# A change to a kernel

A Trainium2 kernel in raw Bass. Each change is traced through the code before it is run; then its result is given, and at the end why.

## The inputs

The reference program's inputs, by name, type and shape:

~~~text
x: float32 [16, 512, 128]
adj: float32 [512, 512]
L0_gnn_Wg0: float32 [128, 128]
L0_gnn_bg0: float32 [128]
L0_gnn_Wg1: float32 [128, 128]
L0_gnn_bg1: float32 [128]
L0_gnn_Wih: float32 [4, 512, 128]
L0_gnn_Whh: float32 [4, 512, 128]
L0_gnn_bih: float32 [4, 512]
L0_gnn_bhh: float32 [4, 512]
L1_gnn_alpha_train: float32 [512]
L1_gnn_w: float32 [128, 128]
L1_gnn_d: float32 [128]
L1_gnn_fc_in_w: float32 [128, 128]
L1_gnn_fc_in_b: float32 [128]
L2_gnn_W1: float32 [128, 128]
L2_gnn_b1: float32 [128]
L2_gnn_W2: float32 [128, 128]
L2_gnn_b2: float32 [128]
L3_gnn_W_lin: float32 [128, 128]
L3_gnn_W_val: float32 [128, 128]
L3_gnn_a: float32 [4, 32]
L3_gnn_W_out: float32 [128, 128]
L3_gnn_src: int32 [256]
L3_gnn_dst: int32 [256]
~~~

## The kernel

This version passes the check below. Parts that the changes do not touch are left out, as marked.

~~~python
from contextlib import ExitStack
import concourse.bass as bass
from concourse import mybir
F32 = mybir.dt.float32
I32 = mybir.dt.int32
ALU = mybir.AluOpType
ACT = mybir.ActivationFunctionType
AX = mybir.AxisListType
ds = bass.ds
P = 128
N = 512
C = N // P
B = 16
D = 128
TINY = 1e-30
HOUSE = N - 2
class Link:
    def __init__(self, eng, sem, lag=0):
        self.eng, self.sem, self.lag, self.n = eng, sem, lag, 0
# ... lines 20 to 24 left out
    def start(self, ins):
        self.n += 1
        ins.then_inc(self.sem, 1)
    def wait(self, back=0):
# ... lines 29 to 40 left out
def take(eng, sem, n=1):
# ... lines 42 to 48 left out
    def sem(name):
        return ctx.enter_context(nc.semaphore(name))
    return sb, ps, sem
def laplacian(nc, k, adj, x):
    with ExitStack() as ctx:
        sb, ps, sem = allocators(nc, ctx)
# ... lines 55 to 67 left out
        pool_link = sem("lap_pool_link")
        block = ctx.enter_context(nc.Block())
        @block.sync
        def _(sp):
            sp.dma_start(k.adj[:], adj.rearrange("(c p) m -> p c m", p=P)).then_inc(adj_loaded, 16)
            for c in range(C):
                sp.dma_start(k.x[:, c], x[:, c * P:(c + 1) * P, :].rearrange("b p d -> p b d")).then_inc(k.x_loaded, 16)
        @block.gpsimd
        def _(pool):
            link = Link(pool, pool_link)
            link(pool.memset(k.ones[:], 1.0))
            pool.affine_select(out=k.ident[:], in_=k.ones[:], compare_op=ALU.is_equal, fill=0.0, base=0,
                               pattern=[[-1, P]], channel_multiplier=1).then_inc(consts, 1)
            pool.iota(k.iota[:], pattern=[[1, N]], base=0, channel_multiplier=0,
                      allow_small_or_imprecise_dtypes=True).then_inc(consts, 1)
            pool.iota(k.node[:], pattern=[[P, C]], base=0, channel_multiplier=1,
                      allow_small_or_imprecise_dtypes=True).then_inc(consts, 1)
        @block.tensor
        def _(pe):
            pe.wait_ge(adj_loaded, 16)
            pe.wait_ge(consts, 3)
            for c in range(C):
                if c >= 2:
                    pe.wait_ge(turn_used, c - 1)
                for r in range(C):
                    last = pe.transpose(turned[:, c % 2, r * P:(r + 1) * P],
                                        k.adj[:, r, c * P:(c + 1) * P], k.ident[:])
                last.then_inc(turn_ready, 1)
            pe.wait_ge(diag_ready, C)
            for c in range(C):
                last = pe.matmul(dinv_row[:, c * P:(c + 1) * P], k.ones[:], dsel[:, c, :], start=True, stop=True)
            last.then_inc(row_ready, 1)
        @block.scalar
        def _(act):
            act.wait_ge(deg_ready, 1)
            act.activation(sums[:, 5, :], sums[:, 4, :], ACT.Sqrt).then_inc(root_ready, 1)
        @block.vector
        def _(dve):
            link = Link(dve, dve_link)
# ... lines 107 to 119 left out
            link(dve.tensor_tensor(deg, deg, diag, ALU.subtract))
            link(dve.tensor_scalar(good, deg, 0.0, None, ALU.is_gt))
            link(dve.tensor_tensor(deg, deg, good, ALU.mult))
            link(dve.tensor_tensor(deg, deg, good, ALU.subtract))
# ... lines 124 to 140 left out
            for c in range(C):
                here = k.neg[:, c, c * P:(c + 1) * P]
                link(dve.scalar_tensor_tensor(out=here, in0=k.ident[:], scalar=tmp[:, c:c + 1], in1=here,
                                              op0=ALU.mult, op1=ALU.add))
NB = 32
DELTA = 2.0 ** -50
def tridiagonal(nc, k):
    with ExitStack() as ctx:
        sb, ps, sem = allocators(nc, ctx)
        BF16 = mybir.dt.bfloat16
        PARTS = 3
# ... lines 152 to 154 left out
        below = sb("below", [P, C, N])
        first = sb("first", [P, C, N])
        vwv = sb("vwv", [P, C, NB + 3, 4])
        x_parts = sb("x_parts", [P, C, PARTS], BF16)
        x_rest = sb("x_rest", [P, C])
# ... lines 160 to 165 left out
        corr_ae = sb("corr_ae", [P, 2, C])
        v_y_ae = sb("v_y_ae", [P, 2, C, PARTS + 1])
        y = sb("y", [P, C])
        inv_mask = sb("inv_mask", [P, C])
        vt_half = sb("vt_half", [P, C])
        v = sb("v", [P, C])
        x_scaled = sb("x_scaled", [P, C])
        y_scaled = sb("y_scaled", [P, C])
        side = sb("side", [P, C])
# ... lines 175 to 177 left out
        tiny = sb("tiny", [P, 1])
        off_panel = sb("off_panel", [P, NB])
# ... lines 180 to 187 left out
        set_up = sem("set_up")
        dve_did = sem("tri_dve_did")
        opened = sem("panel_opened")
        norm_ready = sem("norm_ready2")
        coef_ready = sem("coef_ready")
        row_ready = sem("row_ready2")
        product_ready = sem("product_ready")
        dot_ready = sem("dot_ready")
        root_ready = sem("root_ready2")
        e_ready = sem("e_ready")
        column_ready = sem("column_ready")
        vt_ready = sem("vt_ready")
        half_ready = sem("half_ready")
        turned_ready = sem("turned_ready")
        sides_ready = sem("sides_ready")
        change_ready = sem("change_ready")
# ... lines 204 to 209 stand in the diff
        panels = [(p, p * NB, min(NB, HOUSE - p * NB), p * NB // P) for p in range(N // NB)]
        pos = {}
        def window(c, start, steps):
# ... lines 213 to 228 stand in the diff
            def mark(ins, *name):
                did[0] += 1
                ins.then_inc(dve_did, 1)
                pos[name] = did[0]
            def after(*name):
                dve.wait_ge(dve_did, pos[name])
            def after_all():
                dve.wait_ge(dve_did, did[0])
            dve.wait_ge(set_up, 5)
            mark(dve.memset(vwv[:], 0.0), "clear")
            mark(dve.memset(v_y_ae[:], 0.0), "clear")
            mark(dve.tensor_scalar(A[:], k.neg[:], -1.0, None, ALU.mult), "A")
            after("clear")
            mark(dve.tensor_copy(vwv[:, :, 0, 2], first[:, :, 0]), "e", 0)
            after("A")
            mark(dve.tensor_tensor(y_scaled[:], A[:, :, 0], below[:, :, 0], ALU.mult), "x masked")
            after("x masked")
            mark(dve.scalar_tensor_tensor(out=vwv[:, :, 0, 1], in0=vwv[:, :, 0, 2], scalar=DELTA, in1=y_scaled[:],
                                          op0=ALU.mult, op1=ALU.add), "x", 0)
            mark(dve.scalar_tensor_tensor(out=x_parts[:, :, 0], in0=vwv[:, :, 0, 2], scalar=DELTA, in1=y_scaled[:],
                                          op0=ALU.mult, op1=ALU.add), "x0")
            after("x0")
            mark(dve.tensor_tensor(xx[:], vwv[:, :, 0, 1:3].rearrange("p c t -> p t c"),
                                   vwv[:, :, 0, 1].unsqueeze(1).broadcast_to([P, 2, C]), ALU.mult), "xx")
            mark(dve.tensor_tensor(x_rest[:], vwv[:, :, 0, 1], x_parts[:, :, 0], ALU.subtract), "x_rest")
            mark(dve.tensor_tensor(x_parts[:, :, 1], vwv[:, :, 0, 1], x_parts[:, :, 0], ALU.subtract), "x1")
            after("x1")
            mark(dve.tensor_tensor(x_parts[:, :, 2], x_rest[:], x_parts[:, :, 1], ALU.subtract), "x2", 0)
            mark(dve.tensor_reduce(xx_sum[:], xx[:], AX.X, ALU.add), "xx", 0)
            after_all()
            dve.sem_clear(dve_did)
            did[0] = 0
            dve.nop().then_inc(opened, 1)
            def split(p, c0):
# ... lines 263 to 265 left out
                n_casts = sum(2 * (C - pc0) for pp, _, _, pc0 in panels if pp < p and pc0 < C - 1)
                for i, r in enumerate(range(c0, C)):
                    dve.wait_ge(cast_ready, n_casts + i + 1)
                    mark(dve.tensor_tensor(rest[:, r, o:N], A[:, r, o:N], parts[:, 0, r, o:N], ALU.subtract), "rest", p, r)
                for i, r in enumerate(range(c0, C)):
                    dve.wait_ge(cast_ready, n_casts + (C - c0) + i + 1)
                    mark(dve.tensor_tensor(parts[:, 2, r, o:N], rest[:, r, o:N], parts[:, 1, r, o:N], ALU.subtract),
                         "split", p)
            def step(j, row, c0, last):
                n = C - c0
                here, there = j % 2, 1 - j % 2
                x, e = vwv[:, c0:C, here, 1], vwv[:, c0:C, here, 2]
                x_next, e_next = vwv[:, c0:C, there, 1], vwv[:, c0:C, there, 2]
                s, alpha = norm_of(n)[:, 0:1], norm_of(n)[:, 1:2]
                nb, h = off_panel[:, j:j + 1], tau_panel[:, j:j + 1]
                mask = below[:, c0:C, row + 1]
                corr, ae = corr_ae[:, 0, c0:C], corr_ae[:, 1, c0:C]
                w = vwv[:, c0:C, 2 + j, 1]
                def scaled(out, by):
                    return dve.tensor_tensor(out.rearrange("p c (j t) -> p c j t", t=2), vwv[:, c0:C, 2:2 + j, 0:2],
                                             by.rearrange("p (j t) -> p j t", t=2).unsqueeze(1).broadcast_to([P, n, j, 2]),
# ... lines 287 to 293 left out
                mark(dve.tensor_scalar(sgn, alpha, 0.0, 0.5, ALU.is_ge, ALU.subtract), "sgn")
# ... lines 295 to 297 left out
                after("q")
                mark(dve.scalar_tensor_tensor(out=q2, in0=q, scalar=s, in1=root[:], op0=ALU.mult, op1=ALU.add), "q2")
                if j:
                    after("prod_e")
                else:
                    dve.wait_ge(panel_kept, row // NB)
                mark(dve.tensor_reduce(ae, prod_e[:, c0:C, 0:1 + 2 * j], AX.X, ALU.add), "ae", row)
                after("q2")
                mark(dve.tensor_tensor(nb, q2, sgn, ALU.mult), "nb")
                after("nb")
                mark(dve.scalar_tensor_tensor(out=h, in0=nb, scalar=alpha, in1=s, op0=ALU.mult, op1=ALU.add), "h")
                mark(dve.scalar_tensor_tensor(out=v[:, c0:C], in0=e, scalar=nb, in1=x, op0=ALU.mult, op1=ALU.add), "v")
                dve.wait_ge(e_ready, row + 1)
                mark(dve.reciprocal(inv_nb, nb), "inv_nb")
                after("h")
                mark(dve.reciprocal(tau, h), "tau", row)
                if j:
                    dve.wait_ge(coef_ready, row - row // NB)
                    mark(scaled(prod[:, c0:C, 0:2 * j], coef[:, 0:2 * j]), "prod")
                    after("prod")
                    mark(dve.tensor_reduce(corr, prod[:, c0:C, 0:2 * j], AX.X, ALU.add), "corr")
                else:
                    mark(dve.memset(corr, 0.0), "corr")
                after("corr")
                if n > 1:
                    mark(dve.tensor_tensor(v_y_ae[:, :, c0:C, PARTS], corr_ae[:, :, c0:C],
                                           v[:, c0:C].unsqueeze(1).broadcast_to([P, 2, n]), ALU.mult), "v_corr_ae")
                    dve.wait_ge(product_ready, row + 1)
                    mark(dve.tensor_tensor(v_y_ae[:, 0, c0:C, 0:PARTS], product[:, c0:C, :],
                                           v[:, c0:C].unsqueeze(2).broadcast_to([P, n, PARTS]), ALU.mult), "v_y")
                    mark(dve.tensor_reduce(y[:, c0:C], product[:, c0:C, :], AX.X, ALU.add), "y_base")
                    after("v_y")
                    mark(dve.tensor_reduce(pp_sum[:], v_y_ae[:, :, c0:C, :].rearrange("p t c i -> p t (c i)"), AX.X, ALU.add),
                         "pp", row)
# ... lines 332 to 351 stand in the diff
                after("y_kept")
# ... lines 353 to 358 stand in the diff
                mark(dve.scalar_tensor_tensor(out=k2, in0=nb, scalar=v2, in1=v1, op0=ALU.mult, op1=ALU.add), "k2")
                if n >= 3:
# ... lines 361 to 382 stand in the diff
                    after("on_pairs")
                    mark(dve.tensor_reduce(on_pairs_sum[:, 0:2 * j + 2], on_pairs[:, c0:C, 0:2 * j + 2].rearrange("p c f -> p f c"),
                                           AX.X, ALU.add), "on_pairs", row + 1)
            changed = 0
            for p, base, steps, c0 in panels:
                o = c0 * P
                if p == 0:
                    split(0, 0)
                for j in range(steps):
                    step(j, base + j, c0, j == steps - 1)
# ... lines 393 to 398 stand in the diff
                dve.nop().then_inc(opened, 1)
                for r in range(c0, C):
                    changed += 1
                    dve.wait_ge(change_ready, changed)
                    mark(dve.tensor_tensor(A[:, r, o:N], A[:, r, o:N], change[:, r, o:N], ALU.add), "changed", p + 1, r)
                if p + 1 < len(panels):
                    split(p + 1, panels[p + 1][3])
            after_all()
            for c in range(C):
                mark(dve.tensor_tensor(first[:, c, 0:P], A[:, c, c * P:(c + 1) * P], k.ident[:], ALU.mult), "diag")
            after("diag")
            mark(dve.tensor_scalar(first[:, 0, P:2 * P], k.ident[:], A[:, C - 1, N - 2:N - 1], None, ALU.mult), "last")
            after("last")
            dve.nop().then_inc(set_up, 1)
            dve.wait_ge(set_up, 7)
            dve.wait_ge(panel_kept, len(panels))
# ... lines 415 to 420 stand in the diff
                n = C - c0
                if n >= 3:
                    pe.matmul(norm_of(n), k.ones[:], xx_sum[:], start=True, stop=True).then_inc(norm_ready, 1)
                    return
                for c in range(c0, C):
                    last = pe.matmul(norm_of(n), vwv[:, c, j % 2, 1:2].broadcast_to([P, P]), vwv[:, c, j % 2, 1:3],
                                     start=(c == c0), stop=(c == C - 1))
                last.then_inc(norm_ready, 1)
            def coefs(j, c0):
                if c0 == C - 1:
                    pe.matmul(coef[:, 0:2 * j].rearrange("p (j t) -> p j t", t=2), vwv[:, c0, j % 2, 1:2].broadcast_to([P, P]),
                              vwv[:, c0, 2:2 + j, 1:3], start=True, stop=True).then_inc(coef_ready, 1)
                else:
                    pe.matmul(coef[:, 0:2 * j], k.ones[:], on_pairs_sum[:, 0:2 * j], start=True, stop=True)\
                        .then_inc(coef_ready, 1)
            def row_of(row, j, c0):
                c = (row + 1) // P
                pe.matmul(row_e[:, 0:2 * j].rearrange("p (j t) -> p j t", t=2), vwv[:, c, j % 2, 2:3].broadcast_to([P, P]),
                          vwv[:, c, 2:2 + j, 1:3], start=True, stop=True).then_inc(row_ready, 1)
            def products(c0):
                if c0 == C - 1:
                    last = pe.matmul(product[:, c0, 0:1], A[:, c0, c0 * P:N], vwv[:, c0, x_slot, 1:2],
                                     start=True, stop=True)
                else:
                    for r in range(c0, C):
                        for c in range(c0, C):
                            for i in range(PARTS):
                                last = pe.matmul(product[:, r, 0:PARTS], parts[:, i, c, r * P:(r + 1) * P], x_parts[:, c, :],
# ... lines 449 to 451 left out
            pe.wait_ge(opened, 1)
            for p, base, steps, c0 in panels:
                n = C - c0
                for j in range(steps):
                    row = base + j
                    x_slot = j % 2
                    if row:
                        pe.wait_ge(e_ready, row)
                        pe.wait_ge(vt_ready, row)
                    if n <= 2:
                        if j:
                            pe.wait_ge(dve_did, pos["x", row])
                        norm(j, c0)
                    if j:
                        pe.wait_ge(dve_did, pos["w", row - 1])
                        row_of(row, j, c0)
                    if n >= 3:
                        if j:
                            pe.wait_ge(dve_did, pos["xx", row])
                        norm(j, c0)
                        if j:
                            pe.wait_ge(dve_did, pos["on_pairs", row])
# ... lines 474 to 481 stand in the diff
                            pe.wait_ge(dve_did, pos["on_pairs", row])
                        coefs(j, c0)
                    if n > 1:
                        pe.wait_ge(dve_did, pos["pp", row])
                        pe.matmul(totals[:, 0:2], k.ones[:], pp_sum[:], start=True, stop=True).then_inc(dot_ready, 1)
                    else:
                        pe.wait_ge(dve_did, pos["pp", row])
                        pe.matmul(totals[:, 0:2], v[:, c0:C].broadcast_to([P, P]), corr_ae[:, :, c0], start=True, stop=True)\
                            .then_inc(dot_ready, 1)
                o = c0 * P
                pe.wait_ge(vt_ready, base + steps)
                pe.wait_ge(dve_did, pos["w", base + steps - 1])
                for i in range(2):
                    for c in range(c0, C):
                        last = pe.transpose(change[0:4 * steps, i, c * P:(c + 1) * P], window(c, i, steps), k.ident[:])
                last.then_inc(turned_ready, 1)
                pe.wait_ge(sides_ready, 2 * (p + 1))
                for r in range(c0, C):
                    pe.matmul(change[:, r, o:N], vw_t[0:4 * steps, r * P:(r + 1) * P], wv_t[0:4 * steps, o:N],
                              start=True, stop=True).then_inc(change_ready, 1)
                pe.wait_ge(opened, p + 2)
            pe.wait_ge(set_up, 6)
            for c in range(C):
                pe.matmul(change[:, 0, c * P:(c + 1) * P], k.ones[:], first[:, c, 0:P], start=True, stop=True)
            pe.matmul(change[:, 1, 0:P], k.ones[:], first[:, 0, P:2 * P], start=True, stop=True).then_inc(set_up, 1)
        @block.scalar
        def _(act):
            def casts(p, c0, where):
# ... lines 510 to 512 left out
                for r in range(c0, C):
                    if p:
                        act.wait_ge(dve_did, pos["changed", p, r])
                    act.copy(parts[:, 0, r, o:N], A[:, r, o:N]).then_inc(cast_ready, 1)
                for r in range(c0, C):
                    act.wait_ge(dve_did, pos["rest", p, r])
                    act.copy(parts[:, 1, r, o:N], rest[:, r, o:N]).then_inc(cast_ready, 1)
            act.wait_ge(set_up, 5)
            act.wait_ge(opened, 1)
            for p, base, steps, c0 in panels:
                n = C - c0
                casts(p, c0, None)
                for j in range(steps):
                    row = base + j
                    if j == 0:
                        if n == 1:
                            act.wait_ge(dve_did, pos["changed", p, C - 1])
                        act.copy(prod_e[:, c0:C, 0], A[:, c0:C, row + 1]).then_inc(column_ready, 1)
                    act.wait_ge(norm_ready, row + 1)
                    act.activation(root[:], norm_of(n)[:, 0:1], ACT.Sqrt, bias=tiny[:]).then_inc(root_ready, 1)
                    act.copy(vwv[:, c0:C, 1 - j % 2, 2], first[:, c0:C, row + 1]).then_inc(e_ready, 1)
                    act.wait_ge(dve_did, pos["tau", row])
                    act.activation(vwv[:, c0:C, 2 + j, 0:3:2], v[:, c0:C].unsqueeze(2).broadcast_to([P, n, 2]), ACT.Copy,
                                   scale=tau).then_inc(vt_ready, 1)
                    act.wait_ge(vt_ready, row + 1)
                    act.activation(vt_half[:, c0:C], vwv[:, c0:C, 2 + j, 0], ACT.Copy, scale=0.5).then_inc(half_ready, 1)
                    if j + 1 < steps:
                        act.wait_ge(dve_did, pos["ae", row])
                        act.copy(prod_e[:, c0:C, 0], A[:, c0:C, row + 2]).then_inc(column_ready, 1)
                act.wait_ge(turned_ready, p + 1)
                act.copy(wv_t[0:4 * steps, c0 * P:N], change[0:4 * steps, 1, c0 * P:N]).then_inc(sides_ready, 1)
                act.activation(k.off[:, base:base + steps], off_panel[:, 0:steps], ACT.Copy, scale=-1.0)
                act.copy(k.tau[:, base:base + steps], tau_panel[:, 0:steps])
                act.copy(k.refl[:, c0:C, base:base + steps], vwv[:, c0:C, 2:2 + steps, 0])
                act.wait_ge(opened, p + 2)
                act.drain().then_inc(panel_kept, 1)
ROUNDS = 4
CUTS = 15
BLOCK = 8
SPLITS = (N // 32, N // 16, N // 8, N // 4, N // 2)
def eigenvalues(nc, k):
    L = C * CUTS
# ... lines 555 to 557 left out
    with ExitStack() as ctx:
        sb, ps, sem = allocators(nc, ctx)
# ... lines 560 to 564 left out
        steps = sb("steps", [P, CUTS])
# ... lines 566 to 578 left out
        whole = sb("whole", [P, 1])
# ... lines 580 to 597 left out
        set_up = sem("eig_set_up")
        dve_link = sem("eig_dve_link")
        block = ctx.enter_context(nc.Block())
        flat = cut[:].rearrange("p g j -> p (g j)")
        @block.scalar
        def _(act):
            act.nop().then_inc(poly_free, 2)
            with act.Fori(0, (1 + ROUNDS) * H // BLOCK // 2) as _:
                for b in range(2):
                    take(act, poly_full)
                    take(act, sign_free)
                    act.activation(sign[:, b], poly[:, b, :, 1:BLOCK + 2, :], ACT.Sign).then_inc(sign_full, 1)
                    act.drain().then_inc(poly_free, 1)
                    take(act, both_full)
                    take(act, agree_free)
                    act.activation(agree[:], both[:, :, 0:BLOCK * L], ACT.Abs).then_inc(agree_full, 1)
        @block.tensor
        def _(pe):
            pe.nop().then_inc(sign_free, 2)
            pe.nop().then_inc(agree_free, 1)
            pe.wait_ge(set_up, 2)
            def rows_of(b, way, s):
                return sign[:, b, way, s:s + BLOCK, :].rearrange("p s l -> p (s l)")
            def sweep():
                take(pe, total_clear)
                pe.matmul(total[:], identb[:], zero[:], start=True, stop=True, skip_group_check=True)
                with pe.Fori(0, H // BLOCK // 2) as _:
                    for b in range(2):
                        take(pe, sign_full)
                        for way in range(2):
                            here = both[:, way, 0:BLOCK * L]
                            pe.matmul(here, identb[:], rows_of(b, way, 0), start=True, stop=False)
                            last = pe.matmul(here, identb[:], rows_of(b, way, 1), start=False, stop=True)
# ... lines 631 to 648 left out
        def _(dve):
            link = Link(dve, dve_link)
            dve.memset(zero[:], 0.0).then_inc(set_up, 1)
            dve.tensor_copy(identb[:], k.ident[:]).then_inc(set_up, 1)
# ... lines 653 to 655 left out
            for way, src in ((0, k.off[:, 0:H - 1]), (1, k.off[:, H:N - 1][:, ::-1])):
# ... lines 657 to 659 left out
            link(magnitude(dve, k.work[:], k.off[:]))
# ... lines 661 to 663 left out
            link(dve.tensor_scalar(bound[:], bound[:], TINY, None, ALU.add))
# ... lines 665 to 671 left out
            link(dve.tensor_scalar(whole[:], k.node[:, 0:1], float(L), None, ALU.mult))
            link(dve.tensor_scalar(number[:], k.iota[:, 1:L + 1], whole[:], None, ALU.add))
# ... lines 674 to 677 left out
            pair = Link(dve, dve_link, lag=1)
            def sweep():
# ... lines 680 to 682 left out
                for i in range(H // BLOCK // 4):
                    for turn in range(4):
                        b = turn % 2
                        for s in range(BLOCK):
                            row = i * (4 * BLOCK) + (turn * BLOCK + s)
                            last = s == BLOCK - 1
                            for way in range(2):
                                pair(dve.scalar_tensor_tensor(out=term[:, way, :], in0=flat, scalar=rows[:, way, row:row + 1],
                                                              in1=poly[:, b, way, s + 1, :], op0=ALU.subtract, op1=ALU.mult))
# ... lines 692 to 694 left out
                            for way in range(2):
                                pair(dve.scalar_tensor_tensor(out=poly[:, b, way, s + 2, :], in0=poly[:, b, way, s, :],
                                                              scalar=off2[:, way, row:row + 1], in1=term[:, way, :],
                                                              op0=ALU.mult, op1=ALU.subtract))
                                if last and way == 0:
                                    pair(dve.tensor_tensor(size[:], size2[:, :, 0, :], size2[:, :, 1, :], ALU.max))
                                elif last:
# ... lines 702 to 706 left out
                        pair.now(dve.tensor_tensor(poly[:, 1 - b, :, 0:2, :], newest,
                                                   size[:].bitcast(F32).unsqueeze(2).broadcast_to([P, 2, 2, L]), ALU.mult))
                    pair.restart()
                p0, p1, r0, r1 = (poly[:, 0, way, s, :] for way in range(2) for s in range(2))
                e = k.off[:, H - 1:H]
# ... lines 712 to 715 left out
                link(dve.tensor_tensor(m[0], m[0], m[1], ALU.subtract))
# ... lines 717 to 720 left out
                link(dve.tensor_tensor(m[0], m[0], m[3], ALU.subtract))
# ... lines 722 to 738 left out
            with dve.Fori(0, ROUNDS) as _:
                link(dve.tensor_scalar(width[:], width[:], 1.0 / (CUTS + 1), None, ALU.mult))
                link(dve.tensor_scalar(steps[:], k.iota[:, 1:CUTS + 1], width[:], None, ALU.mult))
                link(dve.tensor_tensor(cut[:], steps[:].unsqueeze(1).broadcast_to([P, C, CUTS]),
                                       k.lam[:].unsqueeze(2).broadcast_to([P, C, CUTS]), ALU.add))
                link.restart()
                sweep()
                link(dve.tensor_tensor(fewer[:], count[:].rearrange("p (g j) -> p g j", g=C),
                                       need[:].unsqueeze(2).broadcast_to([P, C, CUTS]), ALU.is_ge))
# ... lines 748 to 754 left out
def diffusion_terms(nc, k):
    dt = 1.0 / STEPS
    from math import comb
    with ExitStack() as ctx:
        sb, ps, sem = allocators(nc, ctx)
# ... lines 760 to 771 left out
        block = ctx.enter_context(nc.Block())
        ready = [0]
        @block.vector
        def _(dve):
            link = Link(dve, dve_link)
            dve.wait_ge(sig, 1)
            link(dve.tensor_scalar(half[:], half[:], 0.5 * dt, None, ALU.mult))
            link(dve.tensor_tensor(S[:], k.adj_t[:], half[:].unsqueeze(1).broadcast_to([P, C, N]), ALU.mult))
            link(dve.tensor_scalar(keep[:], half[:], -1.0, 1.0 - dt, ALU.mult, ALU.add))
            for c in range(C):
                here = slice(c * P, (c + 1) * P)
                link(dve.tensor_tensor(keep[:, here], keep[:, here], k.ident[:], ALU.mult))
                link(dve.tensor_tensor(S[:, c, here], S[:, c, here], keep[:, here], ALU.add))
# ... lines 785 to 810 left out
        def _(act):
            act.activation(half[:], k.alpha[:], ACT.Sigmoid).then_inc(sig, 1)
        @block.tensor
        def _(pe):
            pe.wait_ge(dve_link, ready[1])
            pe.matmul(bank[:, 0, 0:D], k.sq_t[:, 0, :], scaled[:], start=True, stop=True).then_inc(pe_done, 1)
            for j in range(2, STEPS + 1):
                pe.wait_ge(dve_link, ready[j])
                pe.matmul(bank[:, j % 2, 0:D], W[:], power[:, j - 1, :], start=True, stop=True).then_inc(pe_done, 1)
            pe.wait_ge(dve_link, ready[STEPS + 2])
            for i in range(STEPS + 1):
                pe.matmul(bank[:, 2 + i // 4, (i % 4) * D:(i % 4 + 1) * D], k.w[:, 4, :], pi[:, i, :], start=True, stop=True)
                last = pe.matmul(bank[0:1, 5 + i // 4, (i % 4) * D:(i % 4 + 1) * D], k.cols[:, 33:34], pi[:, i, :],
                                 start=True, stop=True)
            last.then_inc(pe_done, 1)
def vectors_and_diffusion(nc, k):
    with ExitStack() as ctx:
        sb, ps, sem = allocators(nc, ctx)
# ... lines 829 to 840 left out
        gam, mask = k.adj, k.u
# ... lines 842 to 851 left out
        block = ctx.enter_context(nc.Block())
        @block.gpsimd
        def _(pool):
            pool.wait_ge(top_ready, 1)
            pool.partition_all_reduce(one[:, 1:2], one[:, 0:1], P, bass.bass_isa.ReduceOp.max).then_inc(tops_ready, 1)
# ... lines 857 to 885 left out
        def _(pe):
            for n, step in enumerate(ORDER):
                kind, i = step[0], step[1]
                here = bank[:, n % 8, :]
                first = max(n - 7, needed(step) + 1)
                if first > 0:
                    pe.wait_ge(free, first)
                if kind == "turn":
                    for c in range(C):
                        last = pe.transpose(here[:, c * P:(c + 1) * P], k.S[:, c, i * P:(i + 1) * P], k.ident[:])
                elif kind in ("square", "cube"):
                    right = k.S if kind == "square" else S2
                    for c in range(C):
                        last = pe.matmul(here, S_rows[:, c, i * P:(i + 1) * P], right[:, c, :], start=(c == 0),
                                         stop=(c == C - 1))
                elif kind in ("once", "twice"):
                    by = k.S if kind == "once" else S2
                    for c in range(C):
                        last = pe.matmul(here, k.x[:, c, i, :], by[:, c, :], start=(c == 0), stop=(c == C - 1))
                elif kind == "sum":
                    by = S2 if i else k.S
                    for c in range(C):
                        last = pe.matmul(here[0:1, :], k.ones[:, 0:1], by[:, c, :], start=(c == 0), stop=(c == C - 1))
                elif kind == "bias":
                    for nt in range(C):
                        there = here[:, nt * D:(nt + 1) * D]
                        for j in range(3):
                            left = sums[0:1, j - 1, nt * P:(nt + 1) * P] if j else k.ones[0:1, :]
                            last = pe.matmul(there, left, k.r[:, 3 * i + j, :], start=(j == 0), stop=(j == 2 and i == 2))
                        if i < 2:
                            for c in range(C):
                                last = pe.matmul(there, S3[:, c, nt * P:(nt + 1) * P], bias[:, (i + 1) % 2, c, :],
                                                 start=False, stop=(c == C - 1))
                else:
                    q, g, nt = step
                    def ahead(c):
                        return pe.matmul(here, S3[:, c, nt * P:(nt + 1) * P],
                                         held(q, g + 1, c).rearrange("p b d -> p (b d)"), start=(c == 0),
                                         stop=(c == C - 1 and g == 1))
                    if g < 2:
                        pe.wait_ge(free, max(first, place[q, g + 1, 0] + 1))
                        ahead(0)
                    for b in range(4):
                        for j in range(3):
                            last = pe.matmul(here[:, b * D:(b + 1) * D], turned(q * 4 + b, j)[:, nt * P:(nt + 1) * P],
# ... lines 931 to 940 left out
        def _(act):
            for n, step in enumerate(ORDER):
                kind, i = step[0], step[1]
                here = bank[:, n % 8, :]
# ... lines 945 to 954 left out
                elif kind == "sum":
                    to, here = sums[:, i, :], here[0:1, :]
                elif kind == "bias":
                    to = bias[:, i % 2, :, :].rearrange("p c d -> p (c d)")
                else:
                    q, g, nt = step
                    to, here = held(q, g, nt), here.rearrange("p (b d) -> p b d", d=D)
                act.copy(to, here).then_inc(free, 1)
        @block.vector
        def _(dve):
# ... lines 965 to 1025 left out
            tol, se, ae = one[:, 2:3], one[:, 3:4], one[:, 4:5]
# ... lines 1027 to 1074 left out
def back_transform(nc, k):
    LEVELS = 7
    with ExitStack() as ctx:
        sb, ps, sem = allocators(nc, ctx)
# ... lines 1079 to 1091 left out
        block = ctx.enter_context(nc.Block())
        @block.gpsimd
        def _(pool):
            pool.affine_select(out=upper[:], in_=k.ones[:], compare_op=ALU.is_gt, fill=0.0, base=0,
                               pattern=[[1, P]], channel_multiplier=-1).then_inc(consts, 1)
# ... lines 1097 to 1193 left out
def load(nc, k, ins):
    with ExitStack() as ctx:
        sb, ps, sem = allocators(nc, ctx)
# ... lines 1197 to 1204 left out
        pool_link = sem("load_pool_link")
        vec = sem("vectors_loaded")
        block = ctx.enter_context(nc.Block())
        @block.sync
        def _(sp):
            sp.wait_ge(k.x_loaded, 16 * C)
        @block.scalar
        def _(act):
            def get(to, name, view):
                act.dma_start(to, view(ins[name])).then_inc(loaded, 16)
            get(wih[:], "L0_gnn_Wih", lambda w: w.rearrange("s (g r) d -> r (s g) d", r=P))
            get(whh[:], "L0_gnn_Whh", lambda w: w.rearrange("s (g r) d -> r (s g) d", r=P))
            for i, name in enumerate(("L1_gnn_w", "L3_gnn_W_lin", "L3_gnn_W_val", "L3_gnn_W_out")):
                get(square[:, i, :], name, lambda w: w)
            for i, name in enumerate(("L0_gnn_Wg0", "L0_gnn_Wg1", "L2_gnn_W1", "L2_gnn_W2", "L1_gnn_fc_in_w")):
                get(k.w[:, i, :], name, lambda w: w)
            act.wait_ge(loaded, 16 * 11)
        @block.gpsimd
        def _(pool):
            pool.dma_start(stack[0:16, :], ins["L0_gnn_bih"].rearrange("s (g r) -> (s g) r", r=P)).then_inc(vec, 16)
            pool.dma_start(stack[16:32, :], ins["L0_gnn_bhh"].rearrange("s (g r) -> (s g) r", r=P)).then_inc(vec, 16)
            for i, name in enumerate(("L2_gnn_b1", "L1_gnn_fc_in_b", "L1_gnn_d")):
                pool.dma_start(stack[32 + i:33 + i, :], ins[name].rearrange("(o r) -> o r", o=1)).then_inc(vec, 16)
            pool.dma_start(stack[35:36, :], ins["L3_gnn_a"].rearrange("(o h) j -> o (h j)", o=1)).then_inc(vec, 16)
            for i, name in enumerate(("L0_gnn_bg0", "L0_gnn_bg1", "L2_gnn_b2")):
                pool.dma_start(k.rows[:, i, :], ins[name].rearrange("(o r) -> o r", o=1)).then_inc(vec, 16)
            pool.dma_start(k.alpha[:], ins["L1_gnn_alpha_train"].rearrange("(o n) -> o n", o=1)
                           .broadcast_to([P, N])).then_inc(vec, 16)
            for i, name in enumerate(("L3_gnn_src", "L3_gnn_dst")):
                pool.dma_start(k.edge_row[:, i, :], ins[name].rearrange("(o e) -> o e", o=1)
                               .broadcast_to([P, E])).then_inc(vec, 16)
            pool.wait_ge(vec, 16 * 12)
            pool.nop().then_inc(pool_link, 1)
        @block.tensor
        def _(pe):
            pe.wait_ge(loaded, 16 * 11)
            pe.wait_ge(pool_link, 1)
            for j, src in enumerate((wih, whh)):
                if j:
                    pe.wait_ge(used, 1)
                for s in range(4):
                    for g in range(4):
                        last = pe.transpose(area[:, s, g * P:(g + 1) * P], src[:, s * 4 + g, :], k.ident[:])
                last.then_inc(turned, 1)
            pe.wait_ge(used, 2)
            for i in range(4):
                pe.transpose(area[:, 0, i * P:(i + 1) * P], square[:, i, :], k.ident[:])
            pe.transpose(area[:, 1, 0:36], stack[0:36, :], k.ident[0:36, 0:36]).then_inc(turned, 1)
        @block.vector
        def _(dve):
            for j, to in enumerate((k.wih_t, k.whh_t)):
                dve.wait_ge(turned, j + 1)
                dve.tensor_copy(to[:], area[:].rearrange("p s (g r) -> p (s g) r", r=P)).then_inc(used, 1)
            dve.wait_ge(turned, 3)
            dve.tensor_copy(k.sq_t[:], area[:, 0, :].rearrange("p (i m) -> p i m", m=P)).then_inc(used, 1)
            dve.tensor_copy(k.cols[:], area[:, 1, 0:36]).then_inc(used, 1)
            dve.wait_ge(used, 4)
            dve.tensor_tensor(k.gate_bias[:], k.cols[:, 0:16], k.cols[:, 16:32], ALU.add).then_inc(used, 1)
            dve.wait_ge(used, 5)
def graph_conv(nc, k):
    with ExitStack() as ctx:
        sb, ps, sem = allocators(nc, ctx)
# ... lines 1267 to 1275 left out
        block = ctx.enter_context(nc.Block())
# ... lines 1277 to 1316 left out
        def _(dve):
            dve.wait_ge(ready[3], 1)
            dve.tensor_copy(bias[:], bank[3][:, 0, 0:D]).then_inc(bias_ready, 1)
            dve.tensor_copy(rowsum[:], bank[3][0:1, 1, :])
            dve.drain().then_inc(done[1], 1)
            dve.wait_ge(bias_ready, 1)
            for i in range(B + 2):
                if i < B:
                    dve.wait_ge(ready[0], i + 1)
                    if i >= 2:
                        dve.wait_ge(ready[1], i - 1)
                    dve.tensor_copy(spread[:, i % 2, :], bank[0][:, i % 2, :]).then_inc(done[0], 1)
                b = i - 2
                if 0 <= b:
                    dve.wait_ge(ready[2], b + 1)
                    if b >= 2:
                        dve.wait_ge(ready[3], b)
                    dve.tensor_tensor(mixed[:, b % 2, :, :], bank[2][:, b % 2, :].rearrange("p (c d) -> p c d", d=D),
                                      bias[:].unsqueeze(1).broadcast_to([P, C, D]), ALU.add).then_inc(done[2], 1)
        @block.scalar
        def _(act):
            for i in range(B + 3):
                b = i - 1
                if 0 <= b < B:
                    act.wait_ge(ready[1], b + 1)
                    if b >= 2:
                        act.wait_ge(ready[2], b - 1)
                    act.activation(hidden[:, b % 2, :], bank[1][:, b % 2, :], ACT.Relu).then_inc(done[1], 1)
                b = i - 3
                if 0 <= b < B:
                    act.wait_ge(ready[3], b + 2)
                    act.activation(k.h[:, b, :], bank[3][:, b % 2, :], ACT.Relu).then_inc(done[3], 1)
def lstms(nc, k):
    with ExitStack() as ctx:
        sb, ps, sem = allocators(nc, ctx)
# ... lines 1352 to 1364 left out
        block = ctx.enter_context(nc.Block())
# ... lines 1366 to 1447 left out
        _, ps, sem = allocators(nc, ctx)
# ... lines 1449 to 1451 left out
        block = ctx.enter_context(nc.Block())
        @block.tensor
        def _(pe):
            for b in range(B):
                if b >= 4:
                    pe.wait_ge(used, b - 3)
                for c in range(C):
                    last = pe.transpose(bank[:, b % 4, c * P:(c + 1) * P], k.h[:, b, c * P:(c + 1) * P], k.ident[:])
                last.then_inc(ready, 1)
        @block.vector
        def _(dve):
            for b in range(B):
                dve.wait_ge(ready, b + 1)
                xb = k.x[:, :, b, :]
                dve.tensor_tensor(xb, xb, bank[:, b % 4, :].rearrange("p (c d) -> p c d", d=D), ALU.add)\
                    .then_inc(used, 1)
def layer_norm(nc, k, tag, out=None):
    R = C * B
    with ExitStack() as ctx:
        sb, _, sem = allocators(nc, ctx)
# ... lines 1472 to 1481 left out
        block = ctx.enter_context(nc.Block())
        @block.scalar
        def _(act):
            for c in range(C):
                act.wait_ge(centred, c + 1)
                act.activation(sq[:, c], k.x[:, c], ACT.Square).then_inc(squared, 1)
            act.wait_ge(var_ready, 1)
            act.activation(root[:], var[:], ACT.Sqrt).then_inc(root_ready, 1)
        @block.vector
        def _(dve):
            link = Link(dve, dve_link)
            per = lambda t, c: t[:, c * B:(c + 1) * B]
            for c in range(C):
                link(dve.tensor_reduce(per(mean, c), k.x[:, c], AX.X, ALU.add))
                link(dve.tensor_scalar(per(mean, c), per(mean, c), 1.0 / D, None, ALU.mult))
                dve.tensor_tensor(k.x[:, c], k.x[:, c], per(mean, c).unsqueeze(2).broadcast_to([P, B, D]),
                                  ALU.subtract).then_inc(centred, 1)
            for c in range(C):
                dve.wait_ge(squared, c + 1)
                link(dve.tensor_reduce(per(var, c), sq[:, c], AX.X, ALU.add))
            dve.tensor_scalar(var[:], var[:], 1.0 / D, 1e-5, ALU.mult, ALU.add).then_inc(var_ready, 1)
            dve.wait_ge(root_ready, 1)
            link(dve.reciprocal(root[:], root[:]))
            for c in range(C):
                link(dve.tensor_tensor(k.x[:, c], k.x[:, c], per(root, c).unsqueeze(2).broadcast_to([P, B, D]),
                                       ALU.mult))
        @block.sync
        def _(sp):
            if out is not None:
                for c in range(C):
                    sp.wait_ge(dve_link, 3 * C + 2 + c)
                    sp.dma_start(out[:, c * P:(c + 1) * P, :].rearrange("b p d -> p b d"), k.x[:, c]).then_inc(stored, 16)
                sp.wait_ge(stored, 16 * C)
def turn_x(nc, k):
    with ExitStack() as ctx:
        _, ps, sem = allocators(nc, ctx)
# ... lines 1518 to 1521 left out
        block = ctx.enter_context(nc.Block())
        @block.tensor
        def _(pe):
            for b in range(B):
                if b >= 4:
                    pe.wait_ge((used_dve, used_act)[b % 2], (b - 4) // 2 + 1)
                for c in range(C):
                    last = pe.transpose(bank[:, b % 4, c * P:(c + 1) * P], k.x[:, c, b, :], k.ident[:])
                last.then_inc(ready, 1)
        @block.vector
        def _(dve):
            for b in range(0, B, 2):
                dve.wait_ge(ready, b + 1)
                dve.tensor_copy(k.h[:, b, :], bank[:, b % 4, :]).then_inc(used_dve, 1)
        @block.scalar
        def _(act):
            for b in range(1, B, 2):
                act.wait_ge(ready, b + 1)
                act.copy(k.h[:, b, :], bank[:, b % 4, :]).then_inc(used_act, 1)
def spectral(nc, k):
    with ExitStack() as ctx:
        sb, ps, sem = allocators(nc, ctx)
# ... lines 1544 to 1552 left out
        block = ctx.enter_context(nc.Block())
# ... lines 1554 to 1591 left out
        def _(dve):
# ... lines 1593 to 1595 left out
            for i in range(B + 2):
# ... lines 1597 to 1602 left out
                if 0 <= b:
                    dve.wait_ge(ready[2], b + 1)
                    dve.tensor_tensor(res[:, :, b, :], bank[2][:, b % 2, :].rearrange("p (c d) -> p c d", d=D),
                                      bias[:].unsqueeze(1).broadcast_to([P, C, D]), ALU.add).then_inc(done[2], 1)
# ... lines 1607 to 1613 left out
        def _(act):
            for b in range(B):
                act.wait_ge(ready[1], b + 1)
                if b >= 2:
                    act.wait_ge(ready[2], b - 1)
                act.activation(hid[:, b % 2, :], bank[1][:, b % 2, :], ACT.Relu, bias=k.cols[:, 32:33])\
                    .then_inc(done[1], 1)
E = 256
HEADS = 4
EC = E // P
def attention(nc, k):
    DH = D // HEADS
    with ExitStack() as ctx:
        sb, ps, sem = allocators(nc, ctx)
# ... lines 1628 to 1637 left out
        mask = sb("amask", [P, EC, E])
# ... lines 1639 to 1658 left out
        block = ctx.enter_context(nc.Block())
        @block.gpsimd
        def _(pool):
            pool.memset(a_cols[:], 0.0).then_inc(pool_done, 1)
# ... lines 1663 to 1753 left out
        def _(act):
            act.wait_ge(to_act, 1)
            act.activation(log_row[:], tmp[:, 0, :], ACT.Ln).then_inc(act_done, 1)
            act.wait_ge(to_act, 2)
            act.activation(score[:], top[:], ACT.Exp).then_inc(act_done, 1)
        @block.vector
        def _(dve):
# ... lines 1761 to 1779 left out
            for h in range(HEADS):
                here = slice(h * DH, (h + 1) * DH)
# ... lines 1782 to 1862 left out
        sb, _, sem = allocators(nc, ctx)
# ... lines 1864 to 1886 left out
            k.refl = sb("refl", [P, C, N])
            k.tau = sb("tau", [P, N])
            k.off = sb("off", [P, N])
# ... lines 1890 to 1933 left out
~~~

## The check

Each version is built for the chip and then run in the instruction-level simulator with its race detector on. The run must end, and the outputs must be finite and agree with the reference within bounds. A version can fail by a data race, a semaphore race, a deadlock, NaN or inf, wrong values, a read of memory that it has not written, or a refusal by the build. The simulator fills memory that was never written with NaN and refuses most reads of bytes that still belong to an earlier tile.

## Change 1, to the kernel above

~~~diff
--- before.py
+++ after.py
@@ -204,6 +204,9 @@
         cast_ready = sem("cast_ready")
         panel_kept = sem("panel_kept")
         pool_link = sem("tri_pool_link")
+        scaled_ready = sem("x_scaled_ready")
+        side_ready = sem("side_ready")
+        parts_ready = sem("x_parts_ready")
         block = ctx.enter_context(nc.Block())
         q, q2, sgn, inv_nb, tau, k2 = (sc[:, i:i + 1] for i in range(6))
         v1, v2 = totals[:, 0:1], totals[:, 1:2]
@@ -213,16 +216,6 @@
             return vwv[:, c].rearrange("p j t -> p (j t)")[:, 8 + start:8 + start + 4 * steps]
         def norm_of(n):
             return totals[:, 2:4] if n >= 3 else change[:, 0, 0:2]
-        @block.gpsimd
-        def _(pool):
-            link = Link(pool, pool_link)
-            link(pool.memset(below[:], 1.0))
-            link(pool.affine_select(out=first[:], in_=below[:], compare_op=ALU.is_equal, fill=0.0, base=-1,
-                                    pattern=[[P, C], [-1, N]], channel_multiplier=1))
-            pool.affine_select(out=below[:], in_=below[:], compare_op=ALU.is_gt, fill=0.0, base=0,
-                               pattern=[[P, C], [-1, N]], channel_multiplier=1).then_inc(set_up, 1)
-            for t, value in ((k.refl, 0.0), (k.tau, 0.0), (k.off, 0.0), (tiny, TINY * 1e-6)):
-                pool.memset(t[:], value).then_inc(set_up, 1)
         @block.vector
         def _(dve):
             did = [0]
@@ -332,20 +325,16 @@
                 else:
                     dve.wait_ge(product_ready, row + 1)
                     mark(dve.tensor_tensor(corr, product[:, c0, 0:1], corr, ALU.add), "pp", row)
-                mark(dve.tensor_scalar(inv_mask[:, c0:C], mask, inv_nb, None, ALU.mult), "inv_mask")
                 if n > 1:
                     after("y_base")
-                    mark(dve.tensor_tensor(y[:, c0:C], y[:, c0:C], corr, ALU.add), "y")
+                    mark(dve.tensor_tensor(y[:, c0:C], y[:, c0:C], corr, ALU.add), "whole", row)
                     whole = y[:, c0:C]
                 else:
                     whole = corr
-                after("inv_mask")
-                mark(dve.scalar_tensor_tensor(out=x_scaled[:, c0:C], in0=x, scalar=tau, in1=inv_mask[:, c0:C], op0=ALU.mult,
-                                              op1=ALU.mult), "x_scaled")
-                if n > 1:
-                    after("y")
-                mark(dve.tensor_tensor(y_scaled[:, c0:C], whole, inv_mask[:, c0:C], ALU.mult), "y_scaled")
-                mark(dve.scalar_tensor_tensor(out=side[:, c0:C], in0=ae, scalar=nb, in1=whole, op0=ALU.mult, op1=ALU.add), "side")
+                    pos["whole", row] = pos["pp", row]
+                after("whole", row)
+                mark(dve.scalar_tensor_tensor(out=y_scaled[:, c0:C], in0=whole, scalar=inv_nb, in1=mask, op0=ALU.mult,
+                                              op1=ALU.mult), "y_scaled")
                 after("y_scaled")
                 mark(dve.scalar_tensor_tensor(out=y_scaled[:, c0:C], in0=e_next, scalar=-DELTA, in1=y_scaled[:, c0:C],
                                               op0=ALU.mult, op1=ALU.add), "y_kept")
@@ -353,6 +342,7 @@
                 def next_x(out):
                     return dve.scalar_tensor_tensor(out=out, in0=x_scaled[:, c0:C], scalar=v1, in1=y_scaled[:, c0:C],
                                                     op0=ALU.mult, op1=ALU.subtract)
+                dve.wait_ge(scaled_ready, row + 1)
                 dve.wait_ge(dot_ready, row + 1)
                 mark(next_x(x_next), "x", row + 1)
                 dve.wait_ge(half_ready, row + 1)
@@ -361,22 +351,17 @@
                     after("x", row + 1)
                     mark(dve.tensor_tensor(xx[:, :, c0:C], vwv[:, c0:C, there, 1:3].rearrange("p c t -> p t c"),
                                            x_next.unsqueeze(1).broadcast_to([P, 2, n]), ALU.mult), "xx")
+                dve.wait_ge(side_ready, row + 1)
                 after("k2")
                 mark(dve.scalar_tensor_tensor(out=w, in0=vt_half[:, c0:C], scalar=k2, in1=side[:, c0:C], op0=ALU.mult,
                                               op1=ALU.subtract), "w", row)
                 if n > 1:
-                    mark(next_x(x_parts[:, c0:C, 0]), "x0")
+                    mark(next_x(x_parts[:, c0:C, 0]), "x0", row + 1)
                 if n >= 3:
                     after("xx")
                     mark(dve.tensor_reduce(xx_sum[:], xx[:, :, c0:C], AX.X, ALU.add), "xx", row + 1)
-                if n > 1:
-                    after("x0")
-                    mark(dve.tensor_tensor(x_parts[:, c0:C, 1], x_next, x_parts[:, c0:C, 0], ALU.subtract), "x1")
-                    mark(dve.tensor_tensor(x_rest[:, c0:C], x_next, x_parts[:, c0:C, 0], ALU.subtract), "x_rest")
-                    after("x_rest")
-                    mark(dve.tensor_tensor(x_parts[:, c0:C, 2], x_rest[:, c0:C], x_parts[:, c0:C, 1], ALU.subtract),
-                         "x2", row + 1)
                 if n > 1 and not last:
+                    after("w", row)
                     mark(dve.tensor_tensor(on_pairs[:, c0:C, 0:2 * j + 2].rearrange("p c (j t) -> p c j t", t=2),
                                            vwv[:, c0:C, 2:3 + j, 1:3],
                                            x_next.unsqueeze(2).unsqueeze(3).broadcast_to([P, n, j + 1, 2]), ALU.mult), "on_pairs")
@@ -393,6 +378,8 @@
                 dve.wait_ge(turned_ready, p + 1)
                 dve.wait_ge(half_ready, base + steps)
                 dve.tensor_copy(vw_t[0:4 * steps, o:N], change[0:4 * steps, 0, o:N]).then_inc(sides_ready, 1)
+                if c0 < C - 1:
+                    dve.wait_ge(parts_ready, base + steps)
                 after_all()
                 dve.sem_clear(dve_did)
                 did[0] = 0
@@ -415,6 +402,37 @@
             mark(dve.tensor_copy(k.diag[:], change[:, 0, :]), "diag")
             mark(dve.tensor_copy(k.off[:, N - 2:N - 1], change[:, 1, P - 1:P]), "off")
             after_all()
+        @block.gpsimd
+        def _(pool):
+            link = Link(pool, pool_link)
+            link(pool.memset(below[:], 1.0))
+            link(pool.affine_select(out=first[:], in_=below[:], compare_op=ALU.is_equal, fill=0.0, base=-1,
+                                    pattern=[[P, C], [-1, N]], channel_multiplier=1))
+            pool.affine_select(out=below[:], in_=below[:], compare_op=ALU.is_gt, fill=0.0, base=0,
+                               pattern=[[P, C], [-1, N]], channel_multiplier=1).then_inc(set_up, 1)
+            for t, value in ((k.refl, 0.0), (k.tau, 0.0), (k.off, 0.0), (tiny, TINY * 1e-6)):
+                pool.memset(t[:], value).then_inc(set_up, 1)
+            pool.wait_ge(opened, 1)
+            for p, base, steps, c0 in panels:
+                n = C - c0
+                for j in range(steps):
+                    row = base + j
+                    here, there = j % 2, 1 - j % 2
+                    x, x_next = vwv[:, c0:C, here, 1], vwv[:, c0:C, there, 1]
+                    nb, whole = off_panel[:, j:j + 1], (y[:, c0:C] if n > 1 else corr_ae[:, 0, c0:C])
+                    pool.wait_ge(dve_did, pos["tau", row])
+                    link(pool.tensor_scalar(x_scaled[:, c0:C], x, tau, inv_nb, ALU.mult, ALU.mult))
+                    pool.tensor_tensor(x_scaled[:, c0:C], x_scaled[:, c0:C], below[:, c0:C, row + 1], ALU.mult)\
+                        .then_inc(scaled_ready, 1)
+                    link(pool.tensor_tensor(side[:, c0:C], corr_ae[:, 1, c0:C], nb.broadcast_to([P, n]), ALU.mult))
+                    pool.wait_ge(dve_did, pos["whole", row])
+                    pool.tensor_tensor(side[:, c0:C], side[:, c0:C], whole, ALU.add).then_inc(side_ready, 1)
+                    if n > 1:
+                        pool.wait_ge(dve_did, pos["x0", row + 1])
+                        link.start(pool.tensor_tensor(x_parts[:, c0:C, 1], x_next, x_parts[:, c0:C, 0], ALU.subtract))
+                        link(pool.tensor_tensor(x_rest[:, c0:C], x_next, x_parts[:, c0:C, 0], ALU.subtract))
+                        pool.tensor_tensor(x_parts[:, c0:C, 2], x_rest[:, c0:C], x_parts[:, c0:C, 1], ALU.subtract)\
+                            .then_inc(parts_ready, 1)
         @block.tensor
         def _(pe):
             def norm(j, c0):
@@ -474,8 +492,8 @@
                             coefs(j, c0)
                     if j == 0:
                         pe.wait_ge(dve_did, pos["split", p] if n > 1 else pos["changed", p, C - 1])
-                    elif n > 1:
-                        pe.wait_ge(dve_did, pos["x2", row])
+                    if n > 1 and row:
+                        pe.wait_ge(parts_ready, row)
                     products(c0)
                     if j and n <= 2:
                         if n == 2:
~~~

### Trace

1. Hunks in diff order.
   - Three semaphores are added: `scaled_ready`, `side_ready`, `parts_ready`.
   - The Pool block moves below the vector block, set-up text unchanged.
   - In `step`, DVE loses `inv_mask`, `x_scaled` and `side`. Mark "y" becomes ("whole", row), and `y_scaled` is rebuilt as whole·inv_nb·mask.
   - DVE gains waits on `scaled_ready` and `side_ready` at row+1. Mark "x0" is keyed by row+1. The `x_parts` 1 and 2 and `x_rest` writes leave DVE, and `after("w", row)` is added.
   - At panel end, `parts_ready` is awaited when c0 < C-1, ahead of `dve.sem_clear(dve_did)`.
   - Pool gains a loop over all panels and steps, writing `x_scaled`, `side`, `x_parts` 1 and 2 and `x_rest`.
   - PE replaces its "x2" wait by `pe.wait_ge(parts_ready, row)`.

2. Does every name in `pos` exist when Pool's block is traced? That block now follows the vector block. "tau", row is marked in `step`. "whole", row is marked for n > 1 and set from "pp" otherwise. "x0", row+1 is marked for n > 1. No key is missing, and this explains the move.

3. Are Pool's operands legal? `x_scaled`, `side`, `x_parts`, `x_rest`, `y`, `corr_ae` and `below` come from `sb(...)`; `vwv` too. `whole` is `y` for n > 1 and `corr_ae[:, 0, c0:C]` for n = 1, so Pool never touches PSUM, which the Trainium skill's PSUM page forbids it. `tau` and `inv_nb` are slices of `sc`, whose allocation is left out; ACT uses `tau` as a scale and, before the change, DVE used both as scalars, and both share one tensor and so one dtype. `nb.broadcast_to([P, n])` is a zero-step read. Nothing illegal shows.

4. Row 0 on Pool. It waits `opened` ≥ 1, then `dve_did` ≥ pos["tau", 0]. "ae", "nb" and "inv_nb" are marked before "tau", so their counts are included. `x_scaled` is made by a `link` call and then multiplied by the mask; Link's call body is left out, but the set-up relies on the same form for a dependent pair. `side` is started from `ae` and `nb`, then pos["whole", 0] orders `y`. pos["x0", 1] comes after "x", 1, so `x_next` and part 0 are both present for the subtractions. `link.start` followed by `link` leaves the pair outstanding before the third subtraction, as the counts in Link suggest.

5. Is anything overwritten while Pool still reads it, within one panel?
   - `inv_nb` and `tau` of row 1 are written after DVE passed `scaled_ready` ≥ 1.
   - `ae` and `y` of row 1 are written after `side_ready` ≥ 1.
   - The next write of `x_parts` 0 follows `product_ready`, and PE reached those products only through `parts_ready`.
   - Pool's next `x_scaled` write waits on "tau" of the next row, which DVE marks after its last `next_x`. Pool's next `x_rest` write waits on a later "x0".

   A middle row such as 17 repeats this with the slots swapped. Inside a panel the hand-offs hold.

6. PE at row 1 and row 32: `parts_ready` ≥ 1 and ≥ 32. Pool gives one increment per row with n > 1, so rows 0 to 31 give 32 and the counts agree. Row 0 uses DVE's initial parts, finished before `opened` ≥ 1. Panels with n = 1 need no parts.

7. `after("w", row)` before "on_pairs": the mark ("w", row) is made just above, so the wait can be met. That pairing reads slot 2+j, which w fills.

8. The panel boundary. `dve_did` is cleared by DVE after each panel:
   `after_all()`, `dve.sem_clear(dve_did)`, `did[0] = 0`, then `dve.nop().then_inc(opened, 1)`.
   Which engines wait on `dve_did`, and what holds each across the clear? PE ends each panel with `pe.wait_ge(opened, p + 2)`. ACT has `act.wait_ge(opened, p + 2)`. Pool's only such line is `pool.wait_ge(opened, 1)`, before the loop. There is none inside `for p, base, steps, c0 in panels`.

9. Numbers for panel 0 into panel 1. A step with n = 4 makes a little over 20 printed marks, plus those left out, so after 32 steps `dve_did` stands at several hundred. In panel 1 the count restarts: 4 "changed" marks, 8 from the split, then the few marks before "tau". pos["tau", 32] is therefore a few tens. After row 31 Pool issues its last subtraction (`parts_ready` reaches 32) and goes straight to `pool.wait_ge(dve_did, pos["tau", 32])`. With the old count still at several hundred, panel 0's increments satisfy it.

10. Could the new `parts_ready` wait close this? `dve.wait_ge(parts_ready, base + steps)` makes DVE wait for Pool's row 31, so Pool's panel 0 waits precede the clear. It says nothing of Pool's panel 1 wait, which follows that increment. Before the clear DVE also waits on `turned_ready`, which PE gives only after eight transposes, and on `half_ready`; that is time enough for Pool to reach its next wait. Neither holds Pool. The wait and the clear are unordered, and the same wait can be met by old increments or by new ones.

11. What follows a premature pass? Pool would compute row 32's `x_scaled` from panel 0's `tau` and `inv_nb`, then raise `scaled_ready` to 33. pos["whole", 32] and pos["x0", 33] are small too, so Pool could run on many rows. Are Pool's early accesses already a data race? The `x_scaled`, `side` and `x_parts` bytes it overwrites were last read by DVE or PE before points Pool has waited for, "x0" at row 32 included. Conflicts come with DVE's panel 1 writes, those of `tau`, `inv_nb` and `corr_ae` among them, which are all after the clear. Bad values or a stall would be later still.

12. For n = 1 panels DVE skips the `parts_ready` wait. `side_ready` already covers Pool's last wait of the panel, but the run into the next panel is equally loose there.

13. Weighing. Operands, names and in-panel ordering close. The fault is the missing per-panel hold on Pool: its "tau" wait for row 32 is unordered with `dve.sem_clear(dve_did)` and is expected to be met by panel 0's count. That is met first, at the first clear; data races on `tau` and `inv_nb` and wrong values rank behind it. The forecast is a semaphore race.

Verdict before the run: it fails with a semaphore race (chance of passing: 4 in 100).

### Result

The version failed with a semaphore race.

~~~text
SemaphoreRace: DVE (I-1953) clears semaphore 112:tri_dve_did from 868 to 0 and is not ordered after Pool (I-25998)'s wait for it >= 21, which this update can make false again: on hardware the wait may pass before that, after it, or never.
~~~

## Trying a fix

Steps 8 to 10 found it: I-1953 clears `tri_dve_did` from 868 at a panel's end, while Pool's I-25998 waits for 21, likely `pos["tau", 32]`. Pool needs a hold on `opened` per panel, as PE and ACT have; that increment follows each clear.

~~~diff
--- before.py
+++ after.py
@@ -413,6 +413,6 @@
             for t, value in ((k.refl, 0.0), (k.tau, 0.0), (k.off, 0.0), (tiny, TINY * 1e-6)):
                 pool.memset(t[:], value).then_inc(set_up, 1)
-            pool.wait_ge(opened, 1)
             for p, base, steps, c0 in panels:
+                pool.wait_ge(opened, p + 1)
                 n = C - c0
                 for j in range(steps):
~~~

DVE raises `opened` to p + 1 only after the previous clear, so each panel's Pool waits follow it. The waits before the next clear are covered by `parts_ready`, or by `side_ready` where n = 1. No cycle appears: DVE raises `opened` before it needs Pool's next panel. In-panel hand-offs recount cleanly; what remains is Link's left-out body and Pool's two-scalar `tensor_scalar`, so passing is likely. Chance of passing: 86 in 100.

The patched version passed the check.

The run confirms that the per-panel hold orders Pool's waits with the clears; the patched version was not run on a chip. That the wait for 21 is `pos["tau", 32]` stays likely, since it rests on a left-out mark. The patch cures the fault and keeps the whole change. It gives up no useful overlap: Pool's first work of a panel needs a "tau" that DVE marks after raising `opened`. No other place needs mending.

## Why change 1 failed

The rule, stated by the message, is that a clear must be ordered with any wait it can make false. Before the change only PE, ACT and DVE itself wait on `dve_did` in the printed lines. PE and ACT end each panel with `wait_ge(opened, p + 2)`.

By the code a chip is harmed: Pool could use panel 0's `tau` and `inv_nb` for row 32 (not run).

The trace in hindsight. Steps 8 to 10 decided it.

Step 11 is false in "were last read by DVE or PE before points Pool has waited for". Pool's row 31 parts are read by PE's row 32 products in panel 1. A row 32 "x0" wait met by the old count does not order Pool's overwrite after that read, so `x_parts` could race too.

Step 10's "time enough" was a guess; the message needs only the missing order. Step 4 rested on Link's left-out body, and its "leaves the pair outstanding" is wrong as worded: the third subtraction reads both results, and the patched version keeps these lines and passes, so the pair must be complete by then. The races on `tau` and `inv_nb` that the trace ranked behind were never reported; in the patched version Pool is held until the clear is done, so they cannot follow from it.

To carry over. When a change makes another engine wait on a semaphore that is cleared each panel, check both sides of the clear: it must come after this engine's last wait of one panel, and the engine's first wait of the next panel must come after it, as for the other waiting engines. An increment that the engine gives between those two waits, and that the clearing engine waits for, secures only the first side.
